# Phase 1 attention pipeline: slot order of softmax normalisation, Q/K evacuation and splitting, and score matmuls across the engines

A Trainium2 kernel in raw Bass, reviewed for correctness before it was run.

## The reference

~~~python
import numpy as np
import jax
import jax.numpy as jnp
def _softmax(x, axis=-1):
    return jax.nn.softmax(x, axis=axis)
def _gelu(x):
    return jax.nn.gelu(x, approximate=True)
def _silu(x):
    return jax.nn.silu(x)
def _sigmoid(x):
    return jax.nn.sigmoid(x)
def _layernorm(x, axis=-1, eps=1e-05):
    m = jnp.mean(x, axis=axis, keepdims=True)
    v = jnp.var(x, axis=axis, keepdims=True)
    return (x - m) / jnp.sqrt(v + eps)
def _scatter_add(tgt, idx, src, axis=0):
    return tgt.at[idx].add(src)
def _segment_sum(src, seg, n):
    return jax.ops.segment_sum(src, seg, n)
kernel_name = 'mk_decoder_preln_d1_seqx_r4_664bbf'
def setup_inputs(seed: int=0):
    np.random.seed(seed)
    _w = jnp.asarray
    def _rec_inputs():
        import jax
        import jax.numpy as jnp
        _rk = jax.random.key(seed)
        x = 0.0001212 + 1 * jax.random.normal(jax.random.fold_in(_rk, 1), (32, 128, 1024), jnp.float32)
        _lenS = 128 - jax.random.randint(jax.random.fold_in(_rk, 7), (32,), 0, max(1, 128 // 4) + 1, jnp.int32)
        _lenS2 = 128 - jax.random.randint(jax.random.fold_in(_rk, 8), (32,), 0, max(1, 128 // 4) + 1, jnp.int32)
        _ctx_4096P = jax.random.normal(jax.random.fold_in(_rk, 11), (32, 16, 1024), jnp.float32)
        _ctx_4096c = jax.random.dirichlet(jax.random.fold_in(_rk, 511), 0.3 * jnp.ones((16,), jnp.float32), (32, 128))
        _ctx_4096t = jnp.einsum('bsk,bkd->bsd', _ctx_4096c, _ctx_4096P)
        _ctx_4096t = _ctx_4096t * jax.lax.rsqrt(jnp.mean(jnp.square(_ctx_4096t)) + 1e-12) * 0.953939
        ctx_4096 = -0.000125008 + 0.999885 * (_ctx_4096t + 0.3 * jax.random.normal(jax.random.fold_in(_rk, 611), (32, 128, 1024), jnp.float32))
        return (x, ctx_4096)
    x, ctx_4096 = _rec_inputs()
    def _L0_attn_setup():
        import jax, jax.numpy as jnp
        import numpy as np
        HEADS = 32
        key = jax.random.key(seed)
        ks = jax.random.split(key, 5)
        H = 1024
        B, S = (2, 512)
        w_scale = 1.0 / np.sqrt(H)
        return {'x': jax.random.normal(ks[0], (B, S, H), dtype=jnp.float32), 'attn_qkvw': jax.random.normal(ks[1], (H, 3 * H), dtype=jnp.float32) * w_scale, 'attn_qkvb': jax.random.normal(ks[2], (3 * H,), dtype=jnp.float32) * 0.02, 'attn_ow': jax.random.normal(ks[3], (H, H), dtype=jnp.float32) * w_scale, 'attn_ob': jax.random.normal(ks[4], (H,), dtype=jnp.float32) * 0.02}
    _L0_attn_all = _L0_attn_setup()
    _L0_attn_in = {k: v for k, v in _L0_attn_all.items() if k in ('attn_qkvw', 'attn_qkvb', 'attn_ow', 'attn_ob')}
    del _L0_attn_all
    def _L0_xattn_setup():
        import jax, jax.numpy as jnp
        import numpy as np
        N, C, S = (16, 128, 1024)
        rng = jax.random.key(seed)
        k1, k2, k3 = jax.random.split(rng, 3)
        return {'key': jax.random.normal(k1, (N, C, S), dtype=jnp.float32), 'value': jax.random.normal(k2, (N, C, S), dtype=jnp.float32), 'query': jax.random.normal(k3, (N, C, S), dtype=jnp.float32)}
    _L0_xattn_all = _L0_xattn_setup()
    _L0_xattn_in = {k: v for k, v in _L0_xattn_all.items() if k in ()}
    del _L0_xattn_all
    def _L0_ffn_setup():
        import jax, jax.numpy as jnp
        import numpy as np
        THRESHOLD = 6.0
        N_OUTLIER_COLS = 16
        def _quantize_weight_rowwise(w):
            scb = jnp.max(jnp.abs(w), axis=1)
            cb = jnp.round(w * (127.0 / jnp.maximum(scb, 1e-08))[:, None])
            cb = jnp.clip(cb, -127.0, 127.0).astype(jnp.int8)
            return (cb, scb)
        key = jax.random.key(seed)
        kx, kw, kb, kc = jax.random.split(key, 4)
        B, S, D, O = (2, 512, 1024, 1024)
        x = jax.random.normal(kx, (B, S, D), dtype=jnp.float32)
        cols = jax.random.choice(kc, D, shape=(N_OUTLIER_COLS,), replace=False)
        x = x.at[:, :, cols].multiply(4.0)
        weight = jax.random.normal(kw, (O, D), dtype=jnp.float32) * 0.02
        bias = jax.random.normal(kb, (O,), dtype=jnp.float32) * 0.01
        return {'x': x, 'weight': weight, 'bias': bias}
    _L0_ffn_all = _L0_ffn_setup()
    _L0_ffn_in = {k: v for k, v in _L0_ffn_all.items() if k in ('weight', 'bias')}
    del _L0_ffn_all
    return {'x': x, 'ctx_4096': ctx_4096, 'L0_attn_attn_qkvw': _L0_attn_in['attn_qkvw'], 'L0_attn_attn_qkvb': _L0_attn_in['attn_qkvb'], 'L0_attn_attn_ow': _L0_attn_in['attn_ow'], 'L0_attn_attn_ob': _L0_attn_in['attn_ob'], 'L0_ffn_weight': _L0_ffn_in['weight'], 'L0_ffn_bias': _L0_ffn_in['bias']}
def reference(x, ctx_4096, L0_attn_attn_qkvw, L0_attn_attn_qkvb, L0_attn_attn_ow, L0_attn_attn_ob, L0_ffn_weight, L0_ffn_bias):
    import jax
    import jax.numpy as jnp
    def _L0_attn_ref(x, attn_qkvw, attn_qkvb, attn_ow, attn_ob):
        import jax, jax.numpy as jnp
        import numpy as np
        HEADS = 32
        B, S, H = x.shape
        hd = H // HEADS
        scale = 1.0 / np.sqrt(hd)
        qkv = x @ attn_qkvw + attn_qkvb
        qkv = qkv.reshape(B, S, 3, HEADS, hd)
        q = jnp.transpose(qkv[:, :, 0], (0, 2, 1, 3))
        k = jnp.transpose(qkv[:, :, 1], (0, 2, 1, 3))
        v = jnp.transpose(qkv[:, :, 2], (0, 2, 1, 3))
        scores = jnp.einsum('bhqd,bhkd->bhqk', q, k) * scale
        probs = jax.nn.softmax(scores, axis=-1)
        ctx = jnp.einsum('bhqk,bhkd->bhqd', probs, v)
        ctx = jnp.transpose(ctx, (0, 2, 1, 3)).reshape(B, S, H)
        return ctx @ attn_ow + attn_ob
    def _L0_xattn_ref(key, value, query):
        import jax, jax.numpy as jnp
        import numpy as np
        N, C, S = (16, 128, 1024)
        KC = key.shape[1]
        sim = jnp.einsum('ncs,nds->ncd', key, query) * KC ** (-0.5)
        sim = jax.nn.softmax(sim, axis=1)
        context = jnp.einsum('ncd,nds->ncs', sim, value)
        return context
    def _L0_ffn_ref(x, weight, bias):
        import jax, jax.numpy as jnp
        import numpy as np
        THRESHOLD = 6.0
        N_OUTLIER_COLS = 16
        def _quantize_weight_rowwise(w):
            scb = jnp.max(jnp.abs(w), axis=1)
            cb = jnp.round(w * (127.0 / jnp.maximum(scb, 1e-08))[:, None])
            cb = jnp.clip(cb, -127.0, 127.0).astype(jnp.int8)
            return (cb, scb)
        CB, SCB = _quantize_weight_rowwise(weight)
        B, S, D = x.shape
        xf = x.reshape(-1, D)
        outlier = jnp.any(jnp.abs(xf) > THRESHOLD, axis=0)
        x_int = jnp.where(outlier[None, :], 0.0, xf)
        x_out = jnp.where(outlier[None, :], xf, 0.0)
        row_absmax = jnp.maximum(jnp.max(jnp.abs(x_int), axis=1), 1e-08)
        Cx = jnp.round(x_int * (127.0 / row_absmax)[:, None]).astype(jnp.int8)
        acc = jnp.matmul(Cx.astype(jnp.int32), CB.T.astype(jnp.int32))
        out_i8 = acc.astype(jnp.float32) * (row_absmax[:, None] / 127.0) * (SCB[None, :] / 127.0)
        W_deq_T = CB.T.astype(jnp.float32) * (SCB / 127.0)[None, :]
        out = out_i8 + jnp.matmul(x_out, W_deq_T) + bias[None, :]
        return out.reshape(B, S, -1)
    x = x + _L0_attn_ref(_layernorm(x, axis=-1), L0_attn_attn_qkvw, L0_attn_attn_qkvb, L0_attn_attn_ow, L0_attn_attn_ob)
    x = x + _L0_xattn_ref(ctx_4096, ctx_4096, _layernorm(x, axis=-1))
    x = x + _L0_ffn_ref(_layernorm(x, axis=-1), L0_ffn_weight, L0_ffn_bias)
    return x
_drawn_inputs = setup_inputs
def setup_inputs(seed=0):
    import zlib
    import numpy as np
    out = dict(_drawn_inputs(seed))
    spreads = {}
    factors = {'L0_ffn_bias': 8.0}
    for name, (base, spread) in spreads.items():
        noise = np.random.default_rng([zlib.crc32(name.encode()), seed]).standard_normal(out[name].shape)
        drawn = base * np.exp(spread * noise) if base else spread * noise
        out[name] = jnp.asarray(drawn.astype(out[name].dtype))
    for name, factor in factors.items():
        out[name] = (out[name] * factor).astype(out[name].dtype)
    return out
~~~

## The kernel before

This version passed the check below.

Parts that the change does not touch are left out, as marked.

~~~python
from contextlib import ExitStack
import concourse.bass as bass
from concourse import mybir
F32 = mybir.dt.float32
F16 = mybir.dt.float16
I32 = mybir.dt.int32
ALU = mybir.AluOpType
ACT = mybir.ActivationFunctionType
AX = mybir.AxisListType
ABSMAX = bass.bass_isa.ReduceOp.absmax
P = 128
NBATCH, S, H = 32, 128, 1024
HEADS = 32
HD = H // HEADS
KT = H // P
GB = 2
NG = NBATCH // GB
GT = GB * S
QUADS = HEADS // 4
CW = 256
NC_QKV = 3 * H // CW
V_CHUNK = 2 * H // CW
HI, LO = 0, 1
PRODUCTS = ((HI, HI), (LO, HI), (HI, LO))
LN_EPS = 1e-5
XN_SCALE = 64.0
TOP = 2.0 ** 14
TINY = 2.0 ** -60
RSQRT_SEED = float(0x5F3759DF)
EXPONENT_BITS = 0x7F800000
ATT_SCALE = float(HD) ** -0.5
OUTLIER = 6.0
STACK = 3 * HD
STACK_INC = 4 * 16
SLOTS = 4 + QUADS
def wait(eng, sem, value):
    if isinstance(value, int) and value <= 0:
        return
    eng.wait_ge(sem, value)
# ... lines 40 to 56 left out
RSQRT_STEPS = 11
def phase1(nc, sb, pb, sem, dram, shared):
# ... lines 59 to 63 left out
    xg = sb("x_group", [P, GB, H], F32)
    xT = [sb(f"xnT{i}", [P, 2, KT, GT], F16) for i in range(2)]
    vv = [sb(f"v{i}", [P, GB, H], F32) for i in range(2)]
    qk32 = sb("qk32", [P, 2, GT], F32)
    qks = sb("qk_parts", [P, 2, 2, GT], F16)
    qst = sb("q_stack", [P, 4, 4, GT], F16)
    kst = sb("k_stack", [P, 4, 4, GT], F16)
    probs = sb("probs", [P, 2, GB, 4, S], F32)
    pT = sb("probsT", [P, GB, 4, S], F32)
    cT = sb("ctxT", [P, GB, 2, KT, S], F16)
    vbias = sb("v_bias", [P, H], F32)
    bcol = sb("qkv_bias_cols", [P, 3 * KT], F32)
    bscaled = sb("qk_bias_scaled", [P, 2 * KT], F32)
    bmax = sb("bias_max", [P, 2, NC_QKV], F32)
    wmax = sb("w_max", [P, 2, NC_QKV], F32)
    wsc = sb("w_scales", [P, 8, NC_QKV], F32)
    escale = sb("exp_scale", [P, 2, 4], F32)
    vsc = sb("ctx_scale", [P, 4], F32)
    stats = sb("ln1_stats", [P, GB, 2, 6], F32)
    mv = sb("ln1_mean_var", [P, GB, 2], F32)
    nwt = sb("ln1_newton", [P, 4, GB], F32)
    mx = sb("score_max", [P, 2, GB, 4], F32)
    negm = sb("neg_max", [P, 2, GB, 4], F32)
    sums = sb("prob_sums", [P, 2, GB, 4], F32)
    rsum = sb("prob_recips", [P, 2, GB, 4], F32)
    acc = [pb(f"acc{i}", [P, 512], F32) for i in range(2)]
    sc_ps = [pb(f"scores{i}", [P, 4, S], F32) for i in range(2)]
    pT_ps = [pb(f"probsT_ps{i}", [P, 4, S], F32) for i in range(2)]
    pv_ps = pb("pv_ps", [P, GB, S], F32)
    xT_ps = pb("xT_ps", [P, GT], F32)
    w_in = [sem("w_in0"), sem("w_in1")]
    bias_in = sem("bias_in")
# ... lines 96 to 108 left out
    xT_tr = sem("xT_transposed")
    xT_hi = sem("xT_hi")
    xT_lo = sem("xT_lo")
    acc_ready = sem("acc_ready")
    v_evac = sem("v_evac")
    qk_evac = sem("qk_evac")
    qk_split = sem("qk_split")
    bounce_out = [sem("q_bounce_out"), sem("k_bounce_out")]
    stack_in = [sem(f"stack_in{i}") for i in range(4)]
    scores_ready = sem("scores_ready")
    max_done = sem("max_done")
    negm_ready = sem("negm_ready")
    exp_done = sem("exp_done")
    recip_done = sem("recip_done")
    norm_done = sem("norm_done")
    pT_ready = sem("pT_ready")
    pT_evac = sem("pT_evac")
    pv_ready = sem("pv_ready")
# ... lines 127 to 132 left out
    late = {s: order[early + s] for s in range(len(order) - early)}
    def s_quad(g, s, first):
        if s >= 6:
            return g, s - 6
        return (g - 1, s + 6) if s < 2 and not first else None
    def t_quad(g, s, first):
        if s >= 7:
            return g, s - 7
        return (g - 1, s + 5) if s < 3 and not first else None
    def c_quad(g, s, first):
        if s >= 8:
            return g, s - 8
        return (g - 1, s + 4) if s < 4 and not first else None
    def sp_chunk(sp, n):
        c = order[n]
# ... lines 148 to 152 left out
    def sp_x(sp, g):
        sp.dma_start(xg[:, :, :], x_d[bass.ds(g * GB, GB)].rearrange("b s h -> s b h")).then_inc(x_in, 16)
    def sp_slot(sp, g, par, s, first, last):
        if s == 0 and not last:
            wait(sp, xT_tr, 8 * (g + 1))
            settle(sp, shared)
            sp_x(sp, g + 1)
        if first and s in late:
            sp_chunk(sp, at[late[s]])
        if s == 3 and not first:
            sp_ctx(sp, g - 1)
        if s >= 4:
# ... lines 165 to 167 left out
            for n, stack in enumerate((qst, kst)):
                room = bounce[j % 4, n]
                sp.wait_ge(qk_split, 32 * g + 4 * j + 2 * n + 2)
                settle(sp, shared)
                for part in (HI, LO):
                    sp.dma_start(room[part].rearrange("d h t -> h d t"), qks[:, n, part, :]
                                 ).then_inc(bounce_out[n], 16)
                sp.wait_ge(bounce_out[n], 32 * (8 * g + j + 1))
                settle(sp, shared)
                pair = HD * (1 - n)
                single = 2 * HD * n
                sp.dma_start(stack[pair:pair + 2 * HD, j % 4, :, :], room.rearrange("r d h t -> (r d) h t")
                             ).then_inc(stack_in[j % 4], 16)
                sp.dma_start(stack[single:single + HD, j % 4, :, :], room[HI]).then_inc(stack_in[j % 4], 16)
    def sp_ctx(sp, g):
        sp.wait_ge(ctx_lo, 8 * (g + 1))
# ... lines 184 to 189 left out
    def sync(sp):
        sp_x(sp, 0)
        sp_chunk(sp, 0)
        with nc.allow_non_contiguous_dma(reason="3072 biases, once"):
            sp.dma_start(bcol[:, :], b_d.rearrange("(j p) -> p j", p=P)).then_inc(bias_in, 16)
        sp.dma_start(vbias[:, :], b_d[2 * H:3 * H].rearrange("(a n) -> a n", a=1).to_broadcast([P, H])
                     ).then_inc(bias_in, 16)
        for n in range(1, early):
            sp_chunk(sp, n)
        def group(g, par, first=False, last=False):
            for s in range(SLOTS):
                sp_slot(sp, g, par, s, first, last)
        group(0, 0, first=True)
        with sp.Fori(0, NG // 2 - 1) as i:
            group(2 * i + 1, 1)
            group(2 * i + 2, 0)
        group(NG - 1, 1, last=True)
        sp_ctx(sp, NG - 1)
        sp.wait_ge(ctx_out, 32 * NG)
        settle(sp, shared)
    def gpsimd(po):
        po.wait_ge(b_absmax, 1)
        nc.gpsimd.partition_all_reduce(bmax[:, 1, :], bmax[:, 0, :], P, ABSMAX).then_inc(b_allmax, 1)
        def chunk(n):
            c = order[n]
            po.wait_ge(w_absmax, n + 1)
            nc.gpsimd.partition_all_reduce(wmax[:, 1, c:c + 1], wmax[:, 0, c:c + 1], P, ABSMAX
                                           ).then_inc(w_allmax, 1)
        def slot(g, par, s, first):
            if first and s in late:
                chunk(at[late[s]])
            if s_quad(g, s, first):
                gq, j = s_quad(g, s, first)
                po.wait_ge(recip_done, 8 * gq + j + 1)
                for b in range(GB):
                    nc.gpsimd.tensor_tensor(
                        probs[:, j % 2, b, :, :], probs[:, j % 2, b, :, :],
                        rsum[:, j % 2, b, :].rearrange("p (h a) -> p h a", a=1).to_broadcast([P, 4, S]),
                        ALU.mult).then_inc(norm_done, 1)
        for n in range(early):
            chunk(n)
        for s in range(SLOTS):
            slot(0, 0, s, True)
        with po.Fori(0, NG // 2 - 1) as i:
            for s in range(SLOTS):
                slot(2 * i + 1, 1, s, False)
            for s in range(SLOTS):
                slot(2 * i + 2, 0, s, False)
        for s in range(SLOTS):
            slot(NG - 1, 1, s, False)
        for s in range(2):
            slot(NG, 0, s, False)
    def scalar(ac):
        def chunk(n):
            c = order[n]
            ac.wait_ge(w_scaled, n + 1)
            nc.scalar.activation(w[:, HI, :, c * CW:(c + 1) * CW], stage[:, n % 2, :, :], ACT.Copy,
                                 scale=wsc[:, 0, c:c + 1]).then_inc(w_hi, 1)
        def normalise(g):
            ac.wait_ge(ln_coef, g + 1)
            for b in range(GB):
                nc.scalar.activation(xg[:, b, :], xg[:, b, :], ACT.Identity, scale=nwt[:, 2, b:b + 1],
                                     bias=nwt[:, 3, b:b + 1]).then_inc(xn_ready, 1)
        def xt_hi(g, par, kt):
            ac.wait_ge(xT_tr, 8 * g + kt + 1)
            nc.scalar.activation(xT[par][:, HI, kt, :], xT_ps[:, :], ACT.Copy).then_inc(xT_hi, 1)
        def slot(g, par, s, first, last, tail=False):
            if c_quad(g, s, first):
                gq, j = c_quad(g, s, first)
                ac.wait_ge(pv_ready, 8 * gq + j + 1)
                if j == 0:
                    wait(ac, ctx_out, 32 * gq)
                nc.scalar.activation(cT[:, :, HI, j, :], pv_ps[:, :, :], ACT.Copy, scale=vsc[:, 2:3]
                                     ).then_inc(ctx_hi, 1)
            if s_quad(g, s, first):
                gq, j = s_quad(g, s, first)
                for b in range(GB):
                    unit = 16 * gq + 2 * j + b
                    ac.wait_ge(negm_ready, unit + 1)
                    wait(ac, pT_ready, unit - 4 + 1)
                    for h in range(4):
                        ins = nc.scalar.activation(
                            probs[:, j % 2, b, h, :], sc_ps[b][:, h, :], ACT.Exp,
                            bias=negm[:, j % 2, b, h:h + 1], scale=escale[:, 0, j // 2:j // 2 + 1],
                            accum_out=sums[:, j % 2, b, h:h + 1])
                    ins.then_inc(exp_done, 1)
            if tail:
                return
            if s == 3 and not last:
                normalise(g + 1)
            if s >= 4:
                j = s - 4
                def evac(n):
                    ac.wait_ge(acc_ready, 20 * g + 4 + 2 * j + n + 1)
                    wait(ac, qk_split, 32 * g + 4 * (j - 1) + 2 * n + 2)
                    jj = n * KT + j
                    c = jj // 2
                    nc.scalar.activation(qk32[:, n, :], acc[n][:, 0:GT], ACT.Identity,
                                         scale=wsc[:, 5, c:c + 1], bias=bscaled[:, jj:jj + 1]
                                         ).then_inc(qk_evac, 1)
                evac(0)
                if not last:
                    wait(ac, acc_ready, 20 * g)
                    xt_hi(g + 1, 1 - par, j)
                evac(1)
            if first and s in late:
                chunk(at[late[s]])
        normalise(0)
        for kt in range(KT):
            xt_hi(0, 0, kt)
        for n in range(early):
            chunk(n)
        for s in range(SLOTS):
            slot(0, 0, s, True, False)
        with ac.Fori(0, NG // 2 - 1) as i:
            for s in range(SLOTS):
                slot(2 * i + 1, 1, s, False, False)
            for s in range(SLOTS):
                slot(2 * i + 2, 0, s, False, False)
        for s in range(SLOTS):
            slot(NG - 1, 1, s, False, True)
        for s in range(4):
            slot(NG, 0, s, False, True, tail=True)
    def vector(ve):
        v = nc.vector
        step = Steps(ve, scale_steps)
        def pow2(out, in_):
            step(v.tensor_scalar(out, in_, TINY, None, ALU.max))
            step(v.tensor_scalar(out.bitcast(I32), out.bitcast(I32), EXPONENT_BITS, None, ALU.bitwise_and))
        def chunk_max(n):
            c = order[n]
            ve.wait_ge(w_in[n % 2], 16 * (n // 2 + 1))
            v.tensor_reduce(wmax[:, 0, c:c + 1], stage[:, n % 2, :, :], AX.XY, ALU.max, apply_absolute_value=True).then_inc(w_absmax, 1)
        def chunk(n):
            c = order[n]
            def col(i):
                return wsc[:, i, c:c + 1]
            ve.wait_ge(w_allmax, n + 1)
            pow2(col(1), wmax[:, 1, c:c + 1])
            step(v.reciprocal(col(0), col(1)))
            v.tensor_scalar(col(0), col(0), TOP, None, ALU.mult).then_inc(w_scaled, 1)
            step(v.tensor_scalar(col(2), col(1), 1.0 / (TOP * XN_SCALE), None, ALU.mult))
# ... lines 332 to 335 left out
            if c < V_CHUNK:
                step(v.reciprocal(col(4), col(3)))
                step(v.tensor_scalar(col(4), col(4), TOP, None, ALU.mult))
                step(v.tensor_scalar(col(5), col(2), col(4), None, ALU.mult))
                step(v.tensor_scalar(bscaled[:, 2 * c:2 * c + 2], bcol[:, 2 * c:2 * c + 2], col(4), None, ALU.mult))
            if 4 <= c < V_CHUNK:
                i = c - 4
                for sign in range(2):
                    factor = ATT_SCALE / TOP ** 2 * (1 - 2 * sign)
                    step(v.tensor_scalar(escale[:, sign, i:i + 1], wsc[:, 3, i:i + 1], col(3), factor,
                                         ALU.mult, ALU.mult))
            if n == 3:
                step(v.tensor_reduce(vsc[:, 0:1], wsc[:, 3, V_CHUNK:], AX.X, ALU.max))
                step(v.reciprocal(vsc[:, 1:2], vsc[:, 0:1]))
                step(v.tensor_scalar(vsc[:, 2:3], vsc[:, 1:2], TOP, None, ALU.mult))
                step(v.tensor_scalar(shared["ctx_unscale"][:, 0:1], vsc[:, 0:1], 1.0 / TOP, None, ALU.mult))
            ve.wait_ge(w_hi, n + 1)
            v.scalar_tensor_tensor(out=w[:, LO, :, c * CW:(c + 1) * CW], in0=stage[:, n % 2, :, :],
                                   scalar=col(0), in1=w[:, HI, :, c * CW:(c + 1) * CW],
                                   op0=ALU.mult, op1=ALU.subtract).then_inc(w_lo, 1)
        def ln_batch(g, b):
            ve.wait_ge(x_in, 16 * (g + 1))
            settle(ve, shared)
            for i in range(2):
                v.bn_stats(stats[:, b, i, :], xg[:, b, 512 * i:512 * (i + 1)]).then_inc(ln_stats, 1)
        ln_ops = GB + RSQRT_STEPS + 1
        def ln_coefs(g):
            ve.wait_ge(ln_stats, 4 * (g + 1))
            st = Steps(ve, ln_steps, ln_ops * g)
            for b in range(GB):
                settle(ve, shared)
                st(v.bn_aggr(mv[:, b, :], stats[:, b, :, :].rearrange("p a c -> p (a c)")))
            rsqrt_newton(v, st, mv[:, :, 1], nwt[:, 0, :], nwt[:, 1, :], nwt[:, 2, :], st)
            st(v.tensor_scalar(nwt[:, 2, :], nwt[:, 1, :], XN_SCALE, None, ALU.mult))
            v.scalar_tensor_tensor(out=nwt[:, 3, :], in0=mv[:, :, 0], scalar=-1.0, in1=nwt[:, 2, :],
                                   op0=ALU.mult, op1=ALU.mult).then_inc(ln_coef, 1)
            assert st.n == ln_ops, st.n
        def xt_lo(g, par, kt):
            ve.wait_ge(xT_hi, 8 * g + kt + 1)
            v.tensor_tensor(xT[par][:, LO, kt, :], xT_ps[:, :], xT[par][:, HI, kt, :], ALU.subtract
                            ).then_inc(xT_lo, 1)
        def slot(g, par, s, first, last, tail=False):
            if first and s in late:
                chunk_max(at[late[s]])
            if c_quad(g, s, first):
                gq, j = c_quad(g, s, first)
                ve.wait_ge(ctx_hi, 8 * gq + j + 1)
                v.scalar_tensor_tensor(out=cT[:, :, LO, j, :], in0=pv_ps[:, :, :], scalar=vsc[:, 2:3],
                                       in1=cT[:, :, HI, j, :], op0=ALU.mult, op1=ALU.subtract
                                       ).then_inc(ctx_lo, 1)
            if s_quad(g, s, first):
                gq, j = s_quad(g, s, first)
                for b in range(GB):
                    unit = 16 * gq + 2 * j + b
                    ve.wait_ge(scores_ready, unit + 1)
                    v.tensor_reduce(mx[:, j % 2, b, :], sc_ps[b][:, :, :], AX.X, ALU.max).then_inc(max_done, 1)
                    ve.wait_ge(max_done, unit + 1)
                    v.tensor_scalar(negm[:, j % 2, b, :], mx[:, j % 2, b, :],
                                    escale[:, 1, j // 2:j // 2 + 1], None, ALU.mult).then_inc(negm_ready, 1)
            if not tail and not last:
                if s in (1, 2):
                    ln_batch(g + 1, s - 1)
                if s == 3:
                    ln_coefs(g + 1)
            if s_quad(g, s, first):
                gq, j = s_quad(g, s, first)
                ve.wait_ge(exp_done, 16 * gq + 2 * j + 2)
                v.reciprocal(rsum[:, j % 2, :, :], sums[:, j % 2, :, :]).then_inc(recip_done, 1)
            def split(n):
                j = s - 4
                ve.wait_ge(qk_evac, 16 * g + 2 * j + n + 1)
                wait(ve, bounce_out[n], 32 * (8 * g + j))
                v.tensor_copy(qks[:, n, HI, :], qk32[:, n, :]).then_inc(qk_split, 1)
                ve.wait_ge(qk_split, 32 * g + 4 * j + 2 * n + 1)
                v.tensor_tensor(qks[:, n, LO, :], qk32[:, n, :], qks[:, n, HI, :], ALU.subtract
                                ).then_inc(qk_split, 1)
            if s >= 4 and not tail:
                split(0)
            if t_quad(g, s, first):
                gq, j = t_quad(g, s, first)
                wait(ve, pv_ready, 8 * gq + j)
                for b in range(GB):
                    ve.wait_ge(pT_ready, 16 * gq + 2 * j + b + 1)
                    v.tensor_copy(pT[:, b, :, :], pT_ps[b][:, :, :]).then_inc(pT_evac, 1)
            if tail:
                return
            if s >= 4:
                if not last:
                    xt_lo(g + 1, 1 - par, s - 4)
                split(1)
            else:
                b, half = s % 2, s // 2
                ve.wait_ge(acc_ready, 20 * g + s + 1)
                for i in range(2):
                    c = V_CHUNK + 2 * half + i
                    cols = slice(half * 512 + i * CW, half * 512 + (i + 1) * CW)
                    ins = v.scalar_tensor_tensor(out=vv[par][:, b, cols], in0=acc[s % 2][:, i * CW:(i + 1) * CW],
                                                 scalar=wsc[:, 2, c:c + 1], in1=vbias[:, cols],
                                                 op0=ALU.mult, op1=ALU.add)
                ins.then_inc(v_evac, 1)
            if first and s in late:
                chunk(at[late[s]])
        ve.wait_ge(bias_in, 32)
        v.tensor_reduce(bmax[:, 0, :], bcol[:, :].rearrange("p (c j) -> p c j", j=2), AX.X, ALU.max, apply_absolute_value=True
                        ).then_inc(b_absmax, 1)
        for b in range(GB):
            ln_batch(0, b)
        ln_coefs(0)
        chunk_max(0)
        for kt in range(KT):
            xt_lo(0, 0, kt)
        for n in range(early):
            if n + 1 < early:
                chunk_max(n + 1)
            chunk(n)
        for s in range(SLOTS):
            slot(0, 0, s, True, False)
        with ve.Fori(0, NG // 2 - 1) as i:
            for s in range(SLOTS):
                slot(2 * i + 1, 1, s, False, False)
# ... lines 456 to 459 left out
        for s in range(4):
            slot(NG, 0, s, False, True, tail=True)
    def tensor(pe):
        t = nc.tensor
        def transpose_x(g, kt):
            pe.wait_ge(xn_ready, GB * (g + 1))
            wait(pe, xT_lo, 8 * g + kt)
            for b in range(GB):
                ins = t.transpose(xT_ps[:, b * S:(b + 1) * S], xg[:, b, kt * P:(kt + 1) * P], ident[:, :])
            ins.then_inc(xT_tr, 1)
        def unit(g, par, s, n, first):
            x = xT[par]
            if s < 4:
                b, half = s % 2, s // 2
                if n == 0:
                    if s < 2:
                        wait(pe, qk_evac, 16 * g - 1 + s)
                    else:
                        pe.wait_ge(v_evac, 4 * g + s - 1)
                    if first:
                        pe.wait_ge(w_lo, 2 * half + 2)
                for kt in range(4 * n, 4 * n + 4):
                    for xp, wp in PRODUCTS:
                        ins = t.matmul(acc[s % 2][:, :], x[:, xp, kt, b * S:(b + 1) * S],
                                       w[:, wp, kt, 2 * H + half * 512:2 * H + (half + 1) * 512],
                                       start=(kt == 0 and xp == wp), stop=(kt == KT - 1 and wp == LO))
                if n == 1:
                    ins.then_inc(acc_ready, 1)
                return
            j = s - 4
            if j == 0:
                pe.wait_ge(v_evac, 4 * g + 3 + n)
            else:
                pe.wait_ge(qk_evac, 16 * g + 2 * (j - 1) + n + 1)
            if first:
                pe.wait_ge(w_lo, at[n * 4 + j // 2] + 1)
            col = n * H + j * P
            for kt in range(KT):
                for xp, wp in PRODUCTS:
                    ins = t.matmul(acc[n][:, 0:GT], w[:, wp, kt, col:col + P], x[:, xp, kt, :],
                                   start=(kt == 0 and xp == wp), stop=(kt == KT - 1 and wp == LO))
            ins.then_inc(acc_ready, 1)
        def slot(g, par, s, first, last, tail=False):
            if s_quad(g, s, first):
                gq, j = s_quad(g, s, first)
                pe.wait_ge(stack_in[j % 4], STACK_INC * (2 * gq + j // 4 + 1))
                for b in range(GB):
                    wait(pe, exp_done, 16 * gq + 2 * j + b - 1)
                    tok = slice(b * S, (b + 1) * S)
                    for h in range(4):
                        ins = t.matmul(sc_ps[b][:, h, :], qst[0:STACK, j % 4, h, tok], kst[0:STACK, j % 4, h, tok],
                                       start=True, stop=True)
                    ins.then_inc(scores_ready, 1)
            if not tail:
                if s == 0:
                    pe.wait_ge(xT_lo, 8 * (g + 1))
                    pe.wait_ge(xT_hi, 8 * (g + 1))
                unit(g, par, s, 0, first)
            if t_quad(g, s, first):
                gq, j = t_quad(g, s, first)
                for b in range(GB):
                    pe.wait_ge(norm_done, 16 * gq + 2 * j + b + 1)
                    wait(pe, pT_evac, 16 * gq + 2 * j + b - 1)
                    for h in range(4):
                        ins = t.transpose(pT_ps[b][:, h, :], probs[:, j % 2, b, h, :], ident[:, :])
                    ins.then_inc(pT_ready, 1)
            if s >= 4 and not last:
                transpose_x(g + 1, s - 4)
            if not tail:
                unit(g, par, s, 1, first)
            if t_quad(g, s, first):
                gq, j = t_quad(g, s, first)
                pq = par if s >= 7 else 1 - par
                wait(pe, ctx_lo, 8 * gq + j)
                pe.wait_ge(v_evac, 4 * gq + 4)
                for b in range(GB):
                    pe.wait_ge(pT_evac, 16 * gq + 2 * j + b + 1)
                    for h in range(4):
                        head = 4 * j + h
                        ins = t.matmul(pv_ps[h * HD:(h + 1) * HD, b, :], vv[pq][:, b, head * HD:(head + 1) * HD],
                                       pT[:, b, h, :], start=True, stop=True, skip_group_check=True)
                ins.then_inc(pv_ready, 1)
        pe.wait_ge(shared["consts_ready"], shared["consts_n"])
        for kt in range(KT):
            transpose_x(0, kt)
        for s in range(SLOTS):
            slot(0, 0, s, True, False)
        with pe.Fori(0, NG // 2 - 1) as i:
# ... lines 548 to 553 left out
        for s in range(3):
            slot(NG, 0, s, False, True, tail=True)
    return {"sync": sync, "gpsimd": gpsimd, "scalar": scalar, "vector": vector, "tensor": tensor}
def phase2(nc, sb, pb, sem, dram, shared):
# ... lines 558 to 569 left out
    colsq = shared["colsq"]
    probs = [sb(f"xprobs{i}", [P, S], F32) for i in range(2)]
    omax = sb("wo_max", [P, 6], F32)
    st2 = sb("ln2_stats", [P, 2, 6], F32)
# ... lines 574 to 602 left out
    max_steps = sem("sim_max_steps")
    negm_ready = sem("sim_negm")
    exp_done = sem("sim_exp")
    recip_done = sem("sim_recip")
    pn_ready = sem("sim_probs")
    d_ready = sem("context_ready")
# ... lines 609 to 615 left out
    def bounds(n, i, par):
        if not isinstance(n, int):
            return True, True, True
        return n < NBATCH, 1 <= n <= NBATCH, n >= 2
# ... lines 620 to 629 left out
    def sync(sp):
# ... lines 631 to 638 left out
        def body(n, i, par):
            is0, is1, is2 = bounds(n, i, par)
            if not is0:
                return
            if not (isinstance(n, int) and n == 0):
                load_cin(n, i, par)
            wait(sp, x1_done, 2 * n - 2)
# ... lines 646 to 652 left out
    def gpsimd(po):
# ... lines 654 to 657 left out
        def body(n, i, par):
            if not bounds(n, i, par)[0]:
                return
            po.wait_ge(x_in[par], 16 * i + 16)
            nc.gpsimd.tensor_tensor(xin[par][:, :], xin[par][:, :], obias[:, :], ALU.add).then_inc(xb_ready, 1)
        rounds(po, body)
    def scalar(ac):
        entered(ac)
        ac.wait_ge(wo_scaled, 1)
        for kt in range(KT):
            nc.scalar.activation(wo[:, HI, kt, :], stage[:, kt, :], ACT.Copy, scale=omax[:, 3:4]).then_inc(wo_hi, 1)
        def evac(n, par, use, dst):
            ac.wait_ge(t_ready[0], 2 * n - 1 + use)
            wait(ac, c_ready, n - 1)
            nc.scalar.activation(dst[:, 0:4, :], t_ps[0][:, :, :], ACT.Copy).then_inc(t_evac[0], 1)
        def body(n, i, par):
            is0, is1, is2 = bounds(n, i, par)
            if is2:
                ac.wait_ge(negm_ready, n - 1)
                nc.scalar.activation(probs[par][:, :], c_ps[:, :], ACT.Exp, bias=sm[:, 1:2], scale=float(P) ** -0.5,
                                     accum_out=sm[:, 2:3]).then_inc(exp_done, 1)
            if is1:
                ac.wait_ge(coef2, n)
                settle(ac, shared)
                nc.scalar.activation(row[:, :], x2[:, n - 1, :], ACT.Identity, scale=nw2[:, 3:4],
                                     bias=nw2[:, 4:5]).then_inc(xn2_ready, 1)
                evac(n, par, 0, xT)
            if is2:
                ac.wait_ge(coef3_ready, n - 1)
# ... lines 687 to 689 left out
                settle(ac, shared)
                nc.scalar.activation(row[:, :], x2[:, n - 2, :], ACT.Square, scale=nw3[:, 3:4],
                                     bias=nw3[:, 4:5]).then_inc(sq_ready, 1)
            if is1:
                evac(n, par, 1, c4T)
        rounds(ac, body)
    def vector(ve):
# ... lines 697 to 704 left out
        step(v.tensor_scalar(omax[:, 2:3].bitcast(I32), omax[:, 2:3].bitcast(I32), EXPONENT_BITS, None,
                             ALU.bitwise_and))
        step(v.reciprocal(omax[:, 5:6], omax[:, 2:3]))
        v.tensor_scalar(omax[:, 3:4], omax[:, 5:6], TOP, None, ALU.mult).then_inc(wo_scaled, 1)
        step(v.tensor_scalar(omax[:, 4:5], omax[:, 2:3], shared["ctx_unscale"][:, 0:1], 1.0 / TOP,
                             ALU.mult, ALU.mult))
        for kt in range(KT):
            ve.wait_ge(wo_hi, kt + 1)
            v.scalar_tensor_tensor(out=wo[:, LO, kt, :], in0=stage[:, kt, :], scalar=omax[:, 3:4],
                                   in1=wo[:, HI, kt, :], op0=ALU.mult, op1=ALU.subtract).then_inc(wo_lo, 1)
        def x1_half(m, par, half):
            cols = slice(half * 512, half * 512 + 512)
# ... lines 717 to 726 left out
        def coefs(m, st, stats, nw, done):
# ... lines 728 to 732 left out
            assert st.n == coef_ops, st.n
        def evac(n, use, dst):
            ve.wait_ge(t_ready[1], 2 * n - 1 + use)
            wait(ve, c_ready, n - 1)
            v.tensor_copy(dst[:, 4:8, :], t_ps[1][:, :, :]).then_inc(t_evac[1], 1)
        def body(n, i, par):
            is0, is1, is2 = bounds(n, i, par)
            if is2:
                ve.wait_ge(c_ready, n - 1)
                v.tensor_reduce(sm[:, 0:1], c_ps[:, :], AX.X, ALU.max).then_inc(max_steps, 1)
                ve.wait_ge(max_steps, n - 1)
                v.tensor_scalar(sm[:, 1:2], sm[:, 0:1], -float(P) ** -0.5, None, ALU.mult).then_inc(negm_ready, 1)
            if is1:
                x1_half(n - 1, 1 - par, 1)
# ... lines 747 to 749 left out
            if is2:
                ve.wait_ge(exp_done, n - 1)
                v.reciprocal(sm[:, 3:4], sm[:, 2:3]).then_inc(recip_done, 1)
                ve.wait_ge(recip_done, n - 1)
                v.tensor_scalar(probs[par][:, :], probs[par][:, :], sm[:, 3:4], None, ALU.mult).then_inc(pn_ready, 1)
            if is0:
                x1_half(n, par, 0)
# ... lines 757 to 766 left out
            if is1:
                evac(n, 0, xT)
            if is2:
                ve.wait_ge(st3_done, 2 * (n - 1))
# ... lines 771 to 773 left out
            if is1:
                evac(n, 1, c4T)
            if is2:
                ve.wait_ge(sq_ready, n - 1)
# ... lines 778 to 780 left out
    def tensor(pe):
        t = nc.tensor
        entered(pe)
        def project(n, par, half, kts):
            for kt in kts:
                if isinstance(n, int) and n == 0 and half == 0:
                    pe.wait_ge(wo_lo, kt + 1)
                for xp, wp in PRODUCTS:
                    ins = t.matmul(a_ps[half][:, :], cin[par][:, xp, kt, :], wo[:, wp, kt, half * 512:half * 512 + 512],
                                   start=(kt == 0 and xp == wp), stop=(kt == KT - 1 and wp == LO))
            return ins
        def transposes(n, src, use):
# ... lines 793 to 798 left out
        def body(n, i, par):
# ... lines 800 to 804 left out
            if is2:
                pe.wait_ge(pn_ready, n - 1)
                for half in range(2):
                    ins = t.matmul(d_ps[half][:, :], probs[par][:, :], c4[par][:, half * 512:half * 512 + 512],
                                   start=True, stop=True)
                ins.then_inc(d_ready, 1)
# ... lines 811 to 821 left out
            if is1:
                for bank in range(2):
                    pe.wait_ge(t_evac[bank], 2 * n)
                wait(pe, exp_done, n - 1)
                for kt in range(KT):
                    ins = t.matmul(c_ps[:, :], xT[:, kt, :], c4T[:, kt, :], start=(kt == 0), stop=(kt == KT - 1))
# ... lines 828 to 830 left out
ROUND = 1.5 * 2.0 ** 23
def phase3(nc, sb, pb, sem, dram, shared):
# ... lines 833 to 937 left out
    def scalar(ac):
# ... lines 939 to 942 left out
        def normalise(n, par):
            wait(ac, xint_ready, n - 1)
            settle(ac, shared)
            nc.scalar.activation(xn[par][:, :], x2[:, n, :], ACT.Identity, scale=coef3[:, n, 0:1],
                                 bias=coef3[:, n, 1:2]).then_inc(xn3_ready, 1)
        def body(n, i, par, last=False):
            if not last:
                normalise(n + 1, 1 - par)
            ac.wait_ge(c_magic, n + 1)
            wait(ac, cxT_tr, n - 1)
            nc.scalar.activation(cx[par][:, :], xi[:, :], ACT.Copy, bias=-ROUND).then_inc(cx_ready, 1)
            ac.wait_ge(cxT_tr, n + 1)
            wait(ac, m_ready, n - 1)
# ... lines 956 to 962 left out
        body(NBATCH - 2, 0, 0)
        body(NBATCH - 1, 0, 1, last=True)
        def fix(n):
            settle(ac, shared)
            nc.scalar.activation(xn[0][:, :], x2[:, n, :], ACT.Identity, scale=coef3[:, n, 0:1],
                                 bias=coef3[:, n, 1:2]).then_inc(f_xn, 1)
            for part in range(2):
                ac.wait_ge(f_tr, 2 * n + part + 1)
# ... lines 971 to 1120 left out
def decoder_layer(nc, dram):
    with ExitStack() as whole:
        def maker(ctx):
            return (lambda name, shape, dt: ctx.enter_context(nc.sbuf_tensor(name, shape, dt)),
                    lambda name, shape, dt: ctx.enter_context(nc.psum_tensor(name, shape, dt)),
                    lambda name: whole.enter_context(nc.semaphore(name)))
# ... lines 1127 to 1177 left out
_INS = {"x": "x", "ctx": "ctx_4096", "qkvw": "L0_attn_attn_qkvw", "qkvb": "L0_attn_attn_qkvb",
        "ow": "L0_attn_attn_ow", "ob": "L0_attn_attn_ob", "fw": "L0_ffn_weight", "fb": "L0_ffn_bias"}
def build(nc):
    shapes = {"x": (NBATCH, S, H), "ctx": (NBATCH, S, H), "qkvw": (H, 3 * H), "qkvb": (3 * H,),
              "ow": (H, H), "ob": (H,), "fw": (H, H), "fb": (H,)}
    dram = {k: nc.dram_tensor(f"in_{k}", s, F32, kind="ExternalInput").ap() for k, s in shapes.items()}
    dram["out"] = nc.dram_tensor("out", (NBATCH, S, H), F32, kind="ExternalOutput").ap()
    dram["attn_ctx"] = nc.dram_tensor("attn_ctx", (NBATCH, P, 2, KT, S), F16, kind="Internal").ap()
    dram["qk_bounce"] = nc.dram_tensor("qk_bounce", (4, 2, 2, HD, 4, GT), F16, kind="Internal").ap()
# ... lines 1187 to 1196 left out
~~~

## The change

The change restaggers the phase 1 software pipeline so that each engine finds its operands ready when it reaches them. The reciprocal and the GpSimd normalisation of a quad move one slot later, to the slot that transposes the quad. PE runs its first projection unit before the scores. ScalarE interleaves its evacuations and the `xt_hi` copy with the two exp batches. VectorE splits Q in the slot that produces it and K at the start of the next slot, so the vector queue does not stall on the second projection unit.

~~~diff
--- before.py
+++ after.py
@@ -217,10 +217,10 @@
                                            ).then_inc(w_allmax, 1)
         def slot(g, par, s, first):
             if first and s in late:
                 chunk(at[late[s]])
-            if s_quad(g, s, first):
-                gq, j = s_quad(g, s, first)
+            if t_quad(g, s, first):
+                gq, j = t_quad(g, s, first)
                 po.wait_ge(recip_done, 8 * gq + j + 1)
                 for b in range(GB):
                     nc.gpsimd.tensor_tensor(
                         probs[:, j % 2, b, :, :], probs[:, j % 2, b, :, :],
@@ -236,9 +236,9 @@
             for s in range(SLOTS):
                 slot(2 * i + 2, 0, s, False)
         for s in range(SLOTS):
             slot(NG - 1, 1, s, False)
-        for s in range(2):
+        for s in range(3):
             slot(NG, 0, s, False)
     def scalar(ac):
         def chunk(n):
             c = order[n]
@@ -260,38 +260,41 @@
                 if j == 0:
                     wait(ac, ctx_out, 32 * gq)
                 nc.scalar.activation(cT[:, :, HI, j, :], pv_ps[:, :, :], ACT.Copy, scale=vsc[:, 2:3]
                                      ).then_inc(ctx_hi, 1)
+            def exps(b):
+                gq, j = s_quad(g, s, first)
+                unit = 16 * gq + 2 * j + b
+                ac.wait_ge(negm_ready, unit + 1)
+                wait(ac, pT_ready, unit - 4 + 1)
+                for h in range(4):
+                    ins = nc.scalar.activation(
+                        probs[:, j % 2, b, h, :], sc_ps[b][:, h, :], ACT.Exp,
+                        bias=negm[:, j % 2, b, h:h + 1], scale=escale[:, 0, j // 2:j // 2 + 1],
+                        accum_out=sums[:, j % 2, b, h:h + 1])
+                ins.then_inc(exp_done, 1)
+            def evac(n):
+                j = s - 4
+                ac.wait_ge(acc_ready, 20 * g + 4 + 2 * j + n + 1)
+                wait(ac, qk_split, 32 * g + 4 * (j - 1) + 2 * n + 2)
+                jj = n * KT + j
+                c = jj // 2
+                nc.scalar.activation(qk32[:, n, :], acc[n][:, 0:GT], ACT.Identity,
+                                     scale=wsc[:, 5, c:c + 1], bias=bscaled[:, jj:jj + 1]
+                                     ).then_inc(qk_evac, 1)
+            if s >= 4 and not tail:
+                evac(0)
             if s_quad(g, s, first):
-                gq, j = s_quad(g, s, first)
-                for b in range(GB):
-                    unit = 16 * gq + 2 * j + b
-                    ac.wait_ge(negm_ready, unit + 1)
-                    wait(ac, pT_ready, unit - 4 + 1)
-                    for h in range(4):
-                        ins = nc.scalar.activation(
-                            probs[:, j % 2, b, h, :], sc_ps[b][:, h, :], ACT.Exp,
-                            bias=negm[:, j % 2, b, h:h + 1], scale=escale[:, 0, j // 2:j // 2 + 1],
-                            accum_out=sums[:, j % 2, b, h:h + 1])
-                    ins.then_inc(exp_done, 1)
+                exps(0)
+            if s >= 4 and not last and not tail:
+                xt_hi(g + 1, 1 - par, s - 4)
+            if s_quad(g, s, first):
+                exps(1)
             if tail:
                 return
             if s == 3 and not last:
                 normalise(g + 1)
             if s >= 4:
-                j = s - 4
-                def evac(n):
-                    ac.wait_ge(acc_ready, 20 * g + 4 + 2 * j + n + 1)
-                    wait(ac, qk_split, 32 * g + 4 * (j - 1) + 2 * n + 2)
-                    jj = n * KT + j
-                    c = jj // 2
-                    nc.scalar.activation(qk32[:, n, :], acc[n][:, 0:GT], ACT.Identity,
-                                         scale=wsc[:, 5, c:c + 1], bias=bscaled[:, jj:jj + 1]
-                                         ).then_inc(qk_evac, 1)
-                evac(0)
-                if not last:
-                    wait(ac, acc_ready, 20 * g)
-                    xt_hi(g + 1, 1 - par, j)
                 evac(1)
             if first and s in late:
                 chunk(at[late[s]])
         normalise(0)
@@ -382,8 +385,25 @@
                 ve.wait_ge(ctx_hi, 8 * gq + j + 1)
                 v.scalar_tensor_tensor(out=cT[:, :, LO, j, :], in0=pv_ps[:, :, :], scalar=vsc[:, 2:3],
                                        in1=cT[:, :, HI, j, :], op0=ALU.mult, op1=ALU.subtract
                                        ).then_inc(ctx_lo, 1)
+            if t_quad(g, s, first):
+                gq, j = t_quad(g, s, first)
+                ve.wait_ge(exp_done, 16 * gq + 2 * j + 2)
+                v.reciprocal(rsum[:, j % 2, :, :], sums[:, j % 2, :, :]).then_inc(recip_done, 1)
+            def split(g, j, n):
+                ve.wait_ge(qk_evac, 16 * g + 2 * j + n + 1)
+                wait(ve, bounce_out[n], 32 * (8 * g + j))
+                v.tensor_copy(qks[:, n, HI, :], qk32[:, n, :]).then_inc(qk_split, 1)
+                ve.wait_ge(qk_split, 32 * g + 4 * j + 2 * n + 1)
+                v.tensor_tensor(qks[:, n, LO, :], qk32[:, n, :], qks[:, n, HI, :], ALU.subtract
+                                ).then_inc(qk_split, 1)
+            if s >= 5:
+                split(g, s - 5, 1)
+            elif s == 0 and not first:
+                split(g - 1, KT - 1, 1)
+            if s >= 4 and not tail:
+                split(g, s - 4, 0)
             if s_quad(g, s, first):
                 gq, j = s_quad(g, s, first)
                 for b in range(GB):
                     unit = 16 * gq + 2 * j + b
@@ -391,39 +411,24 @@
                     v.tensor_reduce(mx[:, j % 2, b, :], sc_ps[b][:, :, :], AX.X, ALU.max).then_inc(max_done, 1)
                     ve.wait_ge(max_done, unit + 1)
                     v.tensor_scalar(negm[:, j % 2, b, :], mx[:, j % 2, b, :],
                                     escale[:, 1, j // 2:j // 2 + 1], None, ALU.mult).then_inc(negm_ready, 1)
-            if not tail and not last:
-                if s in (1, 2):
-                    ln_batch(g + 1, s - 1)
-                if s == 3:
-                    ln_coefs(g + 1)
-            if s_quad(g, s, first):
-                gq, j = s_quad(g, s, first)
-                ve.wait_ge(exp_done, 16 * gq + 2 * j + 2)
-                v.reciprocal(rsum[:, j % 2, :, :], sums[:, j % 2, :, :]).then_inc(recip_done, 1)
-            def split(n):
-                j = s - 4
-                ve.wait_ge(qk_evac, 16 * g + 2 * j + n + 1)
-                wait(ve, bounce_out[n], 32 * (8 * g + j))
-                v.tensor_copy(qks[:, n, HI, :], qk32[:, n, :]).then_inc(qk_split, 1)
-                ve.wait_ge(qk_split, 32 * g + 4 * j + 2 * n + 1)
-                v.tensor_tensor(qks[:, n, LO, :], qk32[:, n, :], qks[:, n, HI, :], ALU.subtract
-                                ).then_inc(qk_split, 1)
-            if s >= 4 and not tail:
-                split(0)
             if t_quad(g, s, first):
                 gq, j = t_quad(g, s, first)
                 wait(ve, pv_ready, 8 * gq + j)
                 for b in range(GB):
                     ve.wait_ge(pT_ready, 16 * gq + 2 * j + b + 1)
                     v.tensor_copy(pT[:, b, :, :], pT_ps[b][:, :, :]).then_inc(pT_evac, 1)
             if tail:
                 return
+            if not last:
+                if s in (1, 2):
+                    ln_batch(g + 1, s - 1)
+                if s == 3:
+                    ln_coefs(g + 1)
             if s >= 4:
                 if not last:
                     xt_lo(g + 1, 1 - par, s - 4)
-                split(1)
             else:
                 b, half = s % 2, s // 2
                 ve.wait_ge(acc_ready, 20 * g + s + 1)
                 for i in range(2):
@@ -499,8 +504,13 @@
                     ins = t.matmul(acc[n][:, 0:GT], w[:, wp, kt, col:col + P], x[:, xp, kt, :],
                                    start=(kt == 0 and xp == wp), stop=(kt == KT - 1 and wp == LO))
             ins.then_inc(acc_ready, 1)
         def slot(g, par, s, first, last, tail=False):
+            if not tail:
+                if s == 0:
+                    pe.wait_ge(xT_lo, 8 * (g + 1))
+                    pe.wait_ge(xT_hi, 8 * (g + 1))
+                unit(g, par, s, 0, first)
             if s_quad(g, s, first):
                 gq, j = s_quad(g, s, first)
                 pe.wait_ge(stack_in[j % 4], STACK_INC * (2 * gq + j // 4 + 1))
                 for b in range(GB):
@@ -509,13 +519,8 @@
                     for h in range(4):
                         ins = t.matmul(sc_ps[b][:, h, :], qst[0:STACK, j % 4, h, tok], kst[0:STACK, j % 4, h, tok],
                                        start=True, stop=True)
                     ins.then_inc(scores_ready, 1)
-            if not tail:
-                if s == 0:
-                    pe.wait_ge(xT_lo, 8 * (g + 1))
-                    pe.wait_ge(xT_hi, 8 * (g + 1))
-                unit(g, par, s, 0, first)
             if t_quad(g, s, first):
                 gq, j = t_quad(g, s, first)
                 for b in range(GB):
                     pe.wait_ge(norm_done, 16 * gq + 2 * j + b + 1)
~~~

## The check

The check is the build for the chip, then a run in the instruction-level simulator with its race detector on. The run must end, and the outputs must be finite and agree with the reference within bounds. The ways it can end:

A. it passes
B. a data race: two accesses to the same memory (SBUF, PSUM or DRAM) that nothing orders, a PSUM bank conflict among them
C. a semaphore race: a wait that different increments can meet, or an increment or clear that is not ordered with a wait and can change what the wait sees
D. deadlock or hang: instructions wait on each other for ever, whether the build finds the cycle, the simulator stops, or the run times out
E. NaN or inf turns up in an output or on the way
F. wrong values: finite, but they differ from the reference by more than the check allows
G. a read of memory that was never written or still holds another tile's data, or an access out of bounds
H. the build refuses the kernel: no space, an operand or instruction that the hardware rules do not allow, or a check of the builder such as low-precision accumulation
I. the chip stops the program with an error

## The review, before the run

**Least trusted: K's split moved one slot later, against SP's program order in the first group.** VectorE now runs `split(g, s - 5, 1)` in slot s. SP was not changed. In its slot 4 + j it still does `sp.wait_ge(qk_split, 32 * g + 4 * j + 2 * n + 2)` for n = 0 and then n = 1. SP therefore cannot leave slot s-1 until VectorE is well into slot s. In steady state that is harmless.

In group 0, SP slot s also issues the weight load: `if first and s in late: sp_chunk(sp, at[late[s]])`. VectorE slot s still opens with `chunk_max(at[late[s]])`, which waits on `w_in[n % 2]` for that same chunk. Trace s = 5:
- SP in slot 4 (j = 0, n = 1) waits for `qk_split >= 4`.
- VectorE's slot 4 does only `split(0, 0, 0)`, so the count is 2. Increments 3 and 4 come from `split(0, 0, 1)` in VectorE slot 5.
- VectorE slot 5 first executes `chunk_max`, waiting for chunk n = early + 5. With early = 4 that is n = 9, `w_in[1] >= 80`. Chunks 1, 3, 5 and 7 give only 64.
- The missing 16 come from SP slot 5, behind the blocked wait.

This is a closed cycle of two in-order queues. It exists whenever 5 is in `late`, that is, when 12 - early >= 6. `early` is in an omitted line. The order starts with four V chunks, since PE waits for `w_lo` 2 and 4 in slots 0 and 2. Q/K chunks are then needed in pairs at slots 4, 6, 8 and 10, so early = 2 or 4 fits naturally. Only early >= 7 escapes. The old `split(1)` ran in slot 4, so SP could reach slot 5.

**qk_split / qk32 / qks.** The increment order is still (j,0), (j,1), (j+1,0). `evac(n)` waits for split (j-1, n), so qk32 is not overwritten early. Tail slot 0 performs `split(NG-1, 7, 1)`, giving 32 increments per group.

**probs, sums, rsum.** Exps of quad j wait for `pT_ready` of quad j-2. That follows its `norm_done`, which follows its reciprocal. The later reciprocal is safe with two buffers: it waits for both exps of j, which follow both normalisations of j-2.

**recip_done / norm_done counts.** `t_quad` covers quads 0–4 in slots 7–11 and 5–7 in the next slots 0–2. GpSimd's tail grew to `range(3)`, and VectorE's tail is 4 slots. Eight reciprocals and sixteen normalisations per group match the waits.

**Removed `wait(ac, acc_ready, 20 * g)`.** `evac(0)` precedes `xt_hi` in the same slot and waits for 20g + 5 + 2j. The earlier readers of `xT[1 - par]` are therefore finished.

**PSUM.** The Trainium skill's PSUM page forbids two engines on one bank and quadrant at once.
- `acc[n]` is guarded by `qk_evac` or `v_evac`.
- `sc_ps[b]` is guarded by `exp_done` of the previous quad, and max precedes exp through `negm_ready`.
- `pT_ps[b]` is guarded by `pT_evac`, `pv_ps` by `ctx_lo`, and `xT_ps` by `xT_lo`.
- The change alters none of these guards.

**Steady-state cycles.** PE unit 0 needs the previous slot's `evac(0)`, and the scores need the previous slot's exps. Transposes need the reciprocal early in VectorE's slot. `xt_hi` needs `transpose_x`, which does not need this slot's exps. SP's load of the next x now follows `split(g-1, 7, 1)` in VectorE slot 0, before `ln_batch` in slot 1. No cycle was found.

**bounce_out / stack_in.** SP issues Q then K per quad. Scores run in slot j + 6, after the K split in slot j + 5. Values and producers are unchanged.

**Numerics, shapes, initialisation.** The arithmetic and access patterns are identical. Only the order moved.

Chances: A 0.11, B 0.03, C 0.01, D 0.82, E 0.00, F 0.01, G 0.01, H 0.01, I 0.00.
Forecast: D.

## The result

The version deadlocked.

~~~text
DeadlockException: Deadlock detected!
simulate(): machine quiescent with 38 timeline(s) still parked — deadlock:
  core 0 I-1090: parked on SemWait { wait: SyncWait { sync_type: semaphore, id: 107, ant_name: Some("w_absmax"), wait_mode: sem_ge_imm, wait_value: Some(10), wait_reg: None }, receive_overhead_ns: 35 }
  core 0 I-1092: parked on DeviceAcquire { device: Engine { engine: Pool, component: WAIT_STAGE }, role: OTHER, parts: DeviceParts { mask: 65535, mode: 0 } }
  core 0 I-1094: parked on DeviceAcquire { device: Engine { engine: Pool, component: WAIT_STAGE }, role: OTHER, parts: DeviceParts { mask: 65535, mode: 0 } }
  core 0 I-1096: parked on DeviceAcquire { device: Engine { engine: Pool, component: WAIT_STAGE }, role: OTHER, parts: DeviceParts { mask: 65535, mode: 0 } }
  core 0 I-1097: parked on DeviceAcquire { device: Engine { engine: Pool, component: WAIT_STAGE }, role: OTHER, parts: DeviceParts { mask: 65535, mode: 0 } }
  core 0 I-1099: parked on DeviceAcquire { device: Engine { engine: Pool, component: WAIT_STAGE }, role: OTHER, parts: DeviceParts { mask: 65535, mode: 0 } }
  core 0 I-1100: parked on DeviceAcquire { device: Engine { engine: Pool, component: WAIT_STAGE }, role: OTHER, parts: DeviceParts { mask: 65535, mode: 0 } }
  core 0 I-1102: parked on DeviceAcquire { device: Engine { engine: Pool, component: WAIT_STAGE }, role: OTHER, parts: DeviceParts { mask: 65535, mode: 0 } }
  core 0 I-1103: parked on DeviceAcquire { device: Engine { engine: Pool, component: WAIT_STAGE }, role: OTHER, parts: DeviceParts { mask: 65535, mode: 0 } }
  core 0 I-1106: parked on DeviceAcquire { device: Engine { engine: Pool, component: ISSUE_QUEUE }, role: OTHER, parts: DeviceParts { mask: 65535, mode: 0 } }
  core 0 I-1359: parked on SemWait { wait: SyncWait { sync_type: semaphore, id: 125, ant_name: Some("qk_split"), wait_mode: sem_ge_imm, wait_value: Some(4), wait_reg: None }, receive_overhead_ns: 8 }
  core 0 I-1361: parked on DeviceAcquire { device: Engine { engine: Activation, component: WAIT_STAGE }, role: OTHER, parts: DeviceParts { mask: 65535, mode: 0 } }
  core 0 I-1363: parked on DeviceAcquire { device: Engine { engine: Activation, component: WAIT_STAGE }, role: OTHER, parts: DeviceParts { mask: 65535, mode: 0 } }
  core 0 I-2973: parked on SemWait { wait: SyncWait { sync_type: semaphore, id: 104, ant_name: Some("w_in1"), wait_mode: sem_ge_imm, wait_value: Some(80), wait_reg: None }, receive_overhead_ns: 7 }
[cut]
~~~

## The repair

A later version passed the same check. Against the failing version:

~~~diff
--- before.py
+++ after.py
@@ -151,20 +151,22 @@
         sp.dma_start(stage[:, n % 2, :, :], w_d[:, c * CW:(c + 1) * CW].rearrange("(k p) n -> p k n", p=P)
                      ).then_inc(w_in[n % 2], 16)
     def sp_x(sp, g):
         sp.dma_start(xg[:, :, :], x_d[bass.ds(g * GB, GB)].rearrange("b s h -> s b h")).then_inc(x_in, 16)
     def sp_slot(sp, g, par, s, first, last):
         if s == 0 and not last:
             wait(sp, xT_tr, 8 * (g + 1))
             settle(sp, shared)
             sp_x(sp, g + 1)
-        if first and s in late:
-            sp_chunk(sp, at[late[s]])
+        if first and s == 0:
+            sp_chunk(sp, at[late[0]])
+        if first and s + 1 in late:
+            sp_chunk(sp, at[late[s + 1]])
         if s == 3 and not first:
             sp_ctx(sp, g - 1)
         if s >= 4:
             j = s - 4
             wait(sp, scores_ready, 16 * g + 2 * j - 6)
             settle(sp, shared)
             for n, stack in enumerate((qst, kst)):
                 room = bounce[j % 4, n]
                 sp.wait_ge(qk_split, 32 * g + 4 * j + 2 * n + 2)
~~~

## Why

**The fault.** The change moved K's split on VectorE one slot later. In slots 5 and up, `split(g, s - 5, 1)` now handles the K half of the previous slot. In group 0, two older pieces of code still assume the split happens in its own slot.

- SP in slot 4 + j waits `sp.wait_ge(qk_split, 32 * g + 4 * j + 2 * n + 2)`. Only in slot 5 + j does it issue the next weight chunk, through `if first and s in late: sp_chunk(sp, at[late[s]])`.
- VectorE opens each slot in `late` with `chunk_max(at[late[s]])`, which waits on `w_in` for the chunk SP issues in the slot of the same number.

In code order, VectorE's slot 5 has `chunk_max` first and `split(0, 0, 1)` after it. SP's order is the wait for `qk_split` 4 in slot 4, then the chunk load in slot 5. VectorE waits for a load behind SP's wait. SP waits for two increments behind VectorE's wait. Neither queue can pass its wait.

**The message.** `w_in1` with value 80 is `16 * (n // 2 + 1)` for the odd n = 9. Chunks 1, 3, 5 and 7 give 64. `w_absmax` with value 10 is GpSimd's `po.wait_ge(w_absmax, n + 1)` for the same n.

A wait for `qk_split` 4 occurs twice in group 0:
- SP at j = 0, n = 1;
- ScalarE's `evac(1)` at j = 1, from `32 * g + 4 * (j - 1) + 2 * n + 2`.

The entry names no engine. The Activation entries after it suggest ScalarE. On either queue a wait for `qk_split` 2 comes earlier, so Q's split of slot 4 was done and K's was not. That places VectorE at the head of slot 5. There n = early + 5 = 9, so the omitted `early` is 4. ScalarE and GpSimd are stuck behind the cycle and are not part of it.

**The repair.** The line that cures it is `if first and s + 1 in late:` with `sp_chunk(sp, at[late[s + 1]])`. SP now issues chunk 9 in slot 4, ahead of that slot's `qk_split` waits. `w_in[1]` reaches 80, `chunk_max(9)` passes, and `split(0, 0, 1)` supplies increments 3 and 4.

The failing order would have met the same crossing in slots 6 and 7, with chunks 10 and 11. SP now issues those in slots 5 and 6. The `s == 0` line keeps the load of chunk 4, which no earlier slot could issue. `stage` has two halves (`n % 2`), so one chunk of run-ahead has somewhere to land. The waits inside `sp_chunk` are in omitted lines.

This is a cure: no wait was weakened or removed, and the later version passed the same check.

**Not involved.** GpSimd's move to `t_quad`, the moved reciprocal, `range(3)`, the divided exps, the PE order and the dropped `acc_ready` wait play no part. The `s_quad` and `t_quad` blocks are empty in slot 5 of group 0, since they start at slots 6 and 7. The loop and later groups issue no weight chunks.

**Open.** Only 14 of the 38 parked entries are printed, and none can be assigned to SP with certainty. Placing `chunk_max` after the splits on VectorE should also break the cycle; not run.

## On a chip

It would also hang on a chip. Each engine runs its own instruction stream and meets the others only through semaphores (the Trainium skill's page "Trainium Architecture — The Big Picture"), and these two waits can never be met; "Debugging Trainium Hangs" lists an unsatisfiable set of semaphore waits as a cause of kernel hangs. No chip run is shown.

## The review in hindsight

The review was right in letter and in cause. What decided it was keeping SP's unchanged program next to VectorE's new one and counting group 0 slot by slot: `qk_split` stands at 2, SP needs 4, and "Chunks 1, 3, 5 and 7 give only 64" against the 80 that `chunk_max` needs. The message prints that same 80, and a wait for `qk_split` 4.

It could not read `early`. It handled this by bounding it: with 12 chunks, the cycle exists for every value below 7. The message then fixes the value at 4, one of the two the review thought likely.

It also saw why the steady state is free of the fault: outside group 0 there are no weight loads for VectorE to wait on. Its trace stopped at slot 5. The same crossing waits in slots 6 and 7, so a repair that issued only chunk 9 early would not have sufficed. That is an incompleteness and no error, since the question was how the kernel fails first.

## What to carry to other kernels

When work moves one slot later on one engine, list every queue that waits for its result, and look at what each of those queues issues after that wait. If the moved work now stands behind a wait for one of those later issues, two in-order queues block each other. Trace the first, peeled trip on its own, because it can carry extra loads and waits that the loop body lacks. A producer that must be stalled by its consumer can issue the next load before the wait that stalls it, provided that the buffer the load fills is free and the wait that guards that buffer stays in front of the load.
